# A change to a kernel

A Trainium2 kernel in raw Bass for eight cores. Each change is traced through the code before it is run; then its result is given, and at the end why.

## The inputs

From the reference program:

~~~python
kernel_name = 'mk_hybrid_d1_jaxref_1024_9a2c65'
~~~

The reference program's inputs, by name, type and shape, before any split over the cores:

~~~text
L0_attn_a_x: float32 [16, 2048, 1024]
L0_attn_a_w_q: float32 [1024, 1024]
L0_attn_a_w_k: float32 [1024, 1024]
L0_attn_a_w_v: float32 [1024, 1024]
L0_attn_a_w_o: float32 [1024, 1024]
L0_attn_b_Wqkv: float32 [1024, 3072]
L0_attn_b_bqkv: float32 [3072]
L0_attn_b_Wproj: float32 [1024, 1024]
L0_attn_b_bproj: float32 [1024]
L0_attn_b_gamma: float32 []
L0_ffn_G1_R: float32 [1, 32, 4, 32]
L0_ffn_G2_R: float32 [4, 16, 1, 16]
L0_ffn_G1_I: float32 [1, 32, 4, 32]
L0_ffn_G2_I: float32 [4, 16, 1, 16]
L0_ffn_bias_real: float32 [512]
L0_ffn_bias_imag: float32 [512]
~~~

## The kernel

This version passes the check below. Parts that the changes do not touch are left out, as marked.

~~~python
import contextlib
from math import factorial
import numpy as np
import concourse.bass as bass
import concourse.mybir as mybir
from concourse.bass_utils import run_bass_kernel_spmd
F32 = mybir.dt.float32
BF16 = mybir.dt.bfloat16
AF = mybir.ActivationFunctionType
ALU = mybir.AluOpType
AP = bass.AP
NCORE = 8
SEQ = 2
S = 2048
E = 1024
NT = 16
NPRE = 6
EPS = 1e-5
TWOPI_HI = np.float32(2 * np.pi)
D_HI = np.float32(np.float64(2 * np.pi) - np.float64(TWOPI_HI))
D_LO = np.float32(np.float64(2 * np.pi) - np.float64(TWOPI_HI) - np.float64(D_HI))
PI_HI = np.float32(np.pi)
INV2PI = np.float32(1.0 / np.float64(TWOPI_HI))
TP_A = float(np.float32(np.floor(np.float64(TWOPI_HI) * 512) / 512))
TP_B = float(np.float32(np.float64(TWOPI_HI) - np.float64(TP_A)))
TO_INT = 12582912.0
FREQ = [float(np.float32(np.float64(10000.0) ** (np.float64(i) / 32))) for i in range(32)]
CS = [float(np.float32((-1) ** k / factorial(2 * k + 1))) for k in range(11)]
CC = [float(np.float32((-1) ** k / factorial(2 * k))) for k in range(12)]
CVALS = [0.125, 0.03125, -0.5, -1.0]
ARENA = 210944
O_XT = 0
O_YQ = 32768
O_R3 = 65536
O_QK = O_R3
O_V = O_R3 + 32768
O_P = O_R3 + 57344
O_VB = O_R3
O_MQK = O_R3 + 32768
O_WVP = O_R3 + 49152
O_PT = O_R3 + 32768
O_XT4 = O_R3 + 49152
O_UREP = O_R3 + 53248
O_TQ = O_R3 + 55296
O_R4 = 135168
O_W = O_R4
O_STG = O_R4 + 24576
O_WO = O_R4
O_M = O_R4 + 16384
O_XH2 = O_R4 + 12288
O_STG2 = O_YQ + 24576
O_XS = O_R4 + 28672
O_TAB = 167936
O_XR = 184320
O_XH = 196608
O_TMP = 200704
O_R = 208896
XSLOT1 = [O_XR, O_XR + 4096, O_XR + 8192] + [O_QK + 16384 + i * 4096 for i in range(4)]
XSLOT2 = [O_YQ + i * 4096 for i in range(6)]
XSLOT = [O_XR, O_XR + 4096, O_XR + 8192, O_R3 + 65536]
XSLOTB = [O_XR, O_XR + 4096, O_XR + 8192, O_R3 + 57344, O_R3 + 61440]
class Tally:
    def __init__(self):
        self.n = {}
    def up(self, name, by=1):
        self.n[name] = self.n.get(name, 0) + by
        return self.n[name]
    def at(self, name):
        return self.n.get(name, 0)
SEMS = ("init", "bias", "xl0", "xl1", "xl2", "xl3", "xl4", "xl5", "xl6", "xe0", "xe1", "xe2", "xe3", "xe4", "xe5", "bn", "st1", "sta", "stb", "lg", "veps", "rsl", "rs1", "rsa", "rsb", "nm1", "nma", "nmb",
# ... lines 71 to 76 left out
def build_nc():
    nc = bass.Bass("TRN2", target_bir_lowering=False)
    def din(name, shape, dt=F32):
        return nc.dram_tensor(name, shape, dt, kind="ExternalInput").ap()
# ... lines 81 to 93 left out
    out_t = nc.dram_tensor("out", [SEQ, S, E], F32, kind="ExternalOutput").ap()
    xscr = nc.dram_tensor("xscr", [SEQ, S, E], F32, kind="Internal").ap()
    mscr = nc.dram_tensor("mscr", [128, 4, 1536], BF16, kind="Internal").ap()
    mqkscr = nc.dram_tensor("mqkscr", [128, 8, 1024], BF16, kind="Internal").ap()
    wvpscr = nc.dram_tensor("wvpscr", [128, 8, 1024], BF16, kind="Internal").ap()
    tabscr = nc.dram_tensor("tabscr", [2, 128, 512], F32, kind="Internal").ap()
    bbscr = nc.dram_tensor("bbscr", [1, E], F32, kind="Internal").ap()
    with contextlib.ExitStack() as es:
        def sb(name, shape, dt=F32):
            return es.enter_context(nc.sbuf_tensor(name, shape, dt))
        sem = {k: es.enter_context(nc.semaphore("s_" + k)) for k in SEMS}
# ... lines 105 to 124 left out
        ps = es.enter_context(nc.psum_tensor("ps", [128, 4096], F32))
# ... lines 126 to 128 left out
        def bv(off, n, p0=0, p1=128):
            return ar[p0:p1, off // 2:off // 2 + n]
        def fv(off, n, p0=0, p1=128):
            return ar[p0:p1, off // 2:off // 2 + 2 * n].bitcast(F32)
        def bank(b, n=512, at=0):
            return ps[:, b * 512 + at:b * 512 + at + n]
        def bankb(b):
            return psb[:, b * 1024:(b + 1) * 1024]
        def xt(c, tok, n):
            return bv(O_XT + (c * 2048 + tok) * 2, n)
        def yq(s, c, at=0, n=512):
            return bv(O_YQ + (s * 4096 + c * 512 + at) * 2, n)
        def mat(off, c, at, n):
            return bv(off + (c * 1024 + at) * 2, n)
        tq_ = [fv(O_TMP + i * 2048, 512) for i in range(4)]
        cosg, sing = fv(O_STG, 512), fv(O_STG + 2048, 512)
        twt = fv(O_P + 8192, 512)
        bprow = fv(O_R4 + 28672, 1024, 0, 1)
        bkrep = bv(O_XH + 2048, 1024)
        bvrep = bv(O_R, 1024)
        browf, browb = fv(O_TMP, 1024), fv(O_TMP + 4096, 1024)
        yraw, ysum = fv(O_XH, 512), fv(O_XH + 2048, 512)
        def stag(par, ab, off=O_STG):
            return bv(off + (par * 2 + ab) * 1024, 512)
        def front_stag(q, par, ab):
            return stag(par, ab, O_STG2 if q else O_STG)
        def x_first(q, i):
            return fv(XSLOT2[i % 6] if q else XSLOT1[i % 7], 1024)
        def xh_first(q, i):
            return (O_XH2 if q else O_XH) + i % 2 * 2048
        def sp_program(sy):
            n = Tally()
            stage = [0]
            def fence():
                stage[0] += 1
                for k in ("fPE", "fDVE", "fACT"):
                    sy.wait_ge(sem[k], stage[0])
            def shuffle(q, j):
                r = n.up("ro")
                par = (r - 1) % 2
                g, which, s = j // 8, (1 if j % 8 < 4 else 0), j % 4
                sy.wait_ge(sem["ro"], r)
                for hh in range(4):
                    base = O_QK + (((g % 2) * 2 + hh // 2) * 2 + which) * 4096 + s * 1024
                    for ab in range(1 if j < NPRE else 2):
                        p0 = (hh % 2) * 64 + ab * 32
                        sy.dma_start(out=bv(base, 512, p0, p0 + 32),
                                     in_=(front_stag(q, par, ab) if j < NPRE else stag(par, ab))[32 * hh:32 * hh + 32, :]).then_inc(sem[f"sh{par}"], 16)
            for q in range(SEQ):
                for i in range(0 if q else NT):
                    if i >= 7:
                        sy.wait_ge(sem["nm1"], i - 6)
                    sy.dma_start(out=fv(XSLOT1[i % 7], 1024), in_=x_in[q, i * 128:(i + 1) * 128, :]).then_inc(sem[f"xl{i % 7}"], 16)
                if q == 0:
                    sy.dma_start(out=bcol[:, :], in_=bcol_in[:, :]).then_inc(sem["bias"], 16)
                    sy.dma_start(out=lngc[:, :], in_=AP(gam.tensor, 0, [[0, 128], [1, 1]])).then_inc(sem["bias"], 16)
                    sy.dma_start(out=bprow[:, :], in_=bproj[0:1, :]).then_inc(sem["bprow"], 16)
                    for k, tab in ((1, sing), (0, cosg)):
                        sy.wait_ge(sem["tabg"], 2 - k)
                        sy.dma_start(out=tabscr[k], in_=tab).then_inc(sem["tabs"], 16)
                        sy.wait_ge(sem["tabs"], 16 * (2 - k))
                        for r in range(4):
                            sy.dma_start(out=fv(O_TAB + k * 8192, 2048, r * 32, r * 32 + 32),
                                         in_=AP(tabscr.tensor, k * 65536, [[512, 32], [16384, 4], [1, 512]])).then_inc(sem["tabl"], 16)
                for j in range(NPRE):
                    shuffle(q, j)
                if q == 0:
                    sy.wait_ge(sem["bbv"], 1)
                    sy.dma_start(out=bbscr[0:1, :], in_=bprow[:, :]).then_inc(sem["bbs"], 16)
                    sy.wait_ge(sem["pcv"], 16)
                    sy.dma_start(out=wvpscr[:, :, :], in_=bv(O_QK + 16384, 8192)).then_inc(sem["wvps"], 16)
                    sy.wait_ge(sem["wvps"], 16)
                for j in range(NPRE, 32):
                    shuffle(q, j)
                for par in range(2):
                    sy.wait_ge(sem[f"sh{par}"], 128 * 16 * (q + 1))
                sy.wait_ge(sem["vf"], 32 * (q + 1))
                if q == 0:
# ... lines 207 to 222 left out
                for i in range(NT):
                    sy.wait_ge(sem["pb"], q * 16 + i + 1)
                    sy.dma_start(out=xscr[q, i * 128:(i + 1) * 128, :], in_=fv(XSLOT[i % 4], 1024)).then_inc(sem[f"ss{i % 4}"], 16)
                    if i + 4 < NT:
# ... lines 227 to 244 left out
        def pool_program(g_):
            n = Tally()
            stage = [0]
            def fence():
                stage[0] += 1
                for k in ("fPE", "fDVE", "fACT"):
                    g_.wait_ge(sem[k], stage[0])
            def load_group(g):
                g_.dma_start(out=bv(O_W + (g % 2) * 12288, 6144), in_=wqkv_a[g]).then_inc(sem[f"wg{g % 2}"], 16)
            def load_mat(off, src, name):
                for h in range(4):
                    g_.dma_start(out=bv(off + h * 4096, 2048), in_=src[:, h * 2048:(h + 1) * 2048]).then_inc(sem[name], 16)
            def deviation(ab, slot):
                k, r = ab * 4 + slot * 2, ab * 2 + slot
                a = "ab"[ab]
                g_.wait_ge(sem["st" + a], n.up("st" + a))
                g_.tensor_scalar(out=rstd[:, r:r + 1], in0=mv[:, k + 1:k + 2], scalar1=float(EPS), scalar2=None,
                                 op0=ALU.add).then_inc(sem["veps"], 1)
                g_.wait_ge(sem["veps"], n.up("veps"))
                return g_.tensor_tensor(out=rstd[:, r:r + 1], in0=rstd[:, r:r + 1], in1=cpool[:, 2:3], op=ALU.pow)
            def deviation1(i):
                r = i % 4
                g_.wait_ge(sem["st1"], n.up("st1"))
                g_.tensor_scalar(out=rstd1[:, r:r + 1], in0=mv1[:, 2 * r + 1:2 * r + 2], scalar1=float(EPS), scalar2=None,
                                 op0=ALU.add).then_inc(sem["veps"], 1)
                g_.wait_ge(sem["veps"], n.up("veps"))
                g_.tensor_tensor(out=rstd1[:, r:r + 1], in0=rstd1[:, r:r + 1], in1=cpool[:, 2:3], op=ALU.pow).then_inc(sem["rsl"], 1)
                g_.wait_ge(sem["rsl"], n.up("rsl"))
                g_.tensor_scalar(out=nmr[:, r:r + 1], in0=mv1[:, 2 * r:2 * r + 1], scalar1=-1.0, scalar2=rstd1[:, r:r + 1],
                                 op0=ALU.mult, op1=ALU.mult).then_inc(sem["rs1"], 1)
            def value_ones():
                g_.memset(AP(ar, O_V // 2 + 64, [[ARENA // 2, 128], [192, 64], [1, 64]]), 1.0).then_inc(sem["vones"], 1)
# ... lines 277 to 292 left out
            for q in range(SEQ):
# ... lines 294 to 315 left out
                if q == 0:
                    g_.wait_ge(sem["qm"], NPRE)
                    g_.wait_ge(sem["nm1"], 16)
                    g_.wait_ge(sem["bb"], 1)
# ... lines 320 to 322 left out
                    for kc in range(4):
# ... lines 324 to 326 left out
                        for var in range(2):
                            acc = (real, imag)[var]
                            for c in range(4):
                                par = j % 2
                                a_, b_ = fv(O_XR + par * 4096, 512), fv(O_XR + par * 4096 + 2048, 512)
                                for jj in ((0, 1) if j == 0 else (j + 1,)):
                                    if jj < 32:
# ... lines 334 to 336 left out
                                        g_.dma_start(out=fv(o + 2048, 512), in_=bexp[vv, cc, kk * 128:(kk + 1) * 128, :]).then_inc(sem[f"mld{jj % 2}"], 16)
                                g_.wait_ge(sem[f"mld{par}"], 32 * (j // 2 + 1))
                                j += 1
                                if c == 0:
                                    g_.tensor_tensor(out=acc, in0=a_, in1=b_, op=ALU.mult).then_inc(sem["mm"], 1)
                                    g_.wait_ge(sem["mm"], n.up("mm"))
                                else:
                                    g_.tensor_tensor(out=prod, in0=a_, in1=b_, op=ALU.mult).then_inc(sem["mm"], 1)
                                    g_.wait_ge(sem["mm"], n.up("mm"))
                                    g_.tensor_tensor(out=acc, in0=acc, in1=prod, op=ALU.add).then_inc(sem["mm"], 1)
                                    g_.wait_ge(sem["mm"], n.up("mm"))
                        o1, o2, o3 = bv(O_R, 512), bv(O_R + 1024, 512), bv(O_R4 + 30720, 512)
                        if kc:
                            g_.wait_ge(sem["ms"], 48 * kc)
                        g_.tensor_copy(out=o1, in_=real).then_inc(sem["mo"], 1)
                        g_.tensor_tensor(out=prod, in0=real, in1=imag, op=ALU.add).then_inc(sem["mm"], 1)
                        g_.tensor_tensor(out=o3, in0=imag, in1=real, op=ALU.subtract).then_inc(sem["mo"], 1)
                        g_.wait_ge(sem["mm"], n.up("mm"))
                        g_.tensor_scalar(out=o2, in0=prod, scalar1=-1.0, scalar2=None, op0=ALU.mult).then_inc(sem["mo"], 1)
# ... lines 356 to 371 left out
                for i in range(NT + 2):
                    if i < NT:
                        deviation(0, i % 2).then_inc(sem["rsa"], 1)
                    if i < NT:
                        x_ = fv(XSLOT[i % 4], 1024)
                        g_.wait_ge(sem["nma"], 32 * q + i + 1)
                        g_.tensor_tensor(out=x_, in0=x_, in1=browf, op=ALU.add).then_inc(sem["pa"], 1)
                    if i >= 2:
                        x_ = fv(XSLOT[(i - 2) % 4], 1024)
                        g_.wait_ge(sem["nmb"], 16 * q + i - 1)
                        g_.tensor_tensor(out=x_, in0=x_, in1=browb, op=ALU.add).then_inc(sem["pb"], 1)
                    if 1 <= i <= NT:
                        deviation(1, (i - 1) % 2).then_inc(sem["rsb"], 1)
# ... lines 385 to 388 left out
                for i in range(NT):
# ... lines 390 to 397 left out
                    g_.wait_ge(sem["nma"], 32 * q + 16 + i + 1)
                    g_.tensor_tensor(out=x_, in0=x_, in1=browf, op=ALU.add).then_inc(sem["pa"], 1)
                    for k in ahead[1 if i < 15 else 0:]:
                        deviation1(k)
        def pe_program(t):
            n = Tally()
            stage = [0]
            def fence():
                stage[0] += 1
                t.drain().then_inc(sem["fPE"], 1)
                for k in ("fDVE", "fACT"):
                    t.wait_ge(sem[k], stage[0])
            def leave():
                stage[0] += 1
                t.drain().then_inc(sem["fPE"], 1)
            def mm(out, lhsT, rhs, c, last=7):
                return t.matmul(out, lhsT, rhs, start=(c == 0), stop=(c == last), skip_group_check=True)
            def transposes(b, slot):
                for c in range(8):
                    i = t.transpose(bankb(b)[:, c * 128:(c + 1) * 128], bv(O_XH + slot * 2048 + c * 256, 128), identb[:, :])
                return i
            def values_a(g, tile, b, half):
                for c in range(8):
                    i = mm(bank(b, 256, half * 256), xt(c, tile * 128, 128),
                           bv(O_W + (g % 2) * 12288 + 8192 + c * 512, 256), c)
                return i
            def feed_forward(xa, xsum, b, b1):
                for c in range(4):
                    mm(bank(b + 1), xa(c), bv(O_M + (c * 1536 + 1024) * 2, 512), c, 3)
                    i = mm(bank(b), xa(4 + c), bv(O_M + (c * 1536 + 512) * 2, 512), c, 3)
                i.then_inc(sem["fh"], 1)
                t.wait_ge(sem["xsu"], n.up("xsu"))
                for c in range(4):
                    i = mm(bank(b1), bv(xsum + c * 256, 128), bv(O_M + c * 3072, 512), c, 3)
                i.then_inc(sem["fm"], 1)
            def half_rope(g, j, ab, b, c):
                which, s = (1 if j < 4 else 0), j % 4
                return mm(bank(b), bv(O_W + (g % 2) * 12288 + ((which * 2 + ab) * 1024 + c * 128) * 2, 128),
                          xt(c, s * 512, 512), c)
            def first_transposes(q, i, b):
                t.wait_ge(sem["nm1"], 16 * q + i + 1)
                if q or i >= 2:
                    t.wait_ge(sem["te1"], 16 * q + (i if q else i - 1))
                for c in range(8):
                    m = t.transpose(bankb(b)[:, c * 128:(c + 1) * 128], bv(xh_first(q, i) + c * 256, 128), identb[:, :])
                m.then_inc(sem["tp1"], 1)
            def first_values(q, u):
                if u >= 2:
                    t.wait_ge(sem["va"], 8 * q + u - 1)
                b = (2 if q else 0) + u % 2
                values_a(0, 2 * u, b, 0)
                values_a(0, 2 * u + 1, b, 1).then_inc(sem["vf"], 1)
            def first_rope(q, j):
                k = n.up("qm")
                if j >= 2:
                    t.wait_ge(sem["rpm"], k - 2)
                if q and j == 1:
                    t.wait_ge(sem["xf"], 32 * q)
                for ab in range(2):
                    for c in range(8):
                        i = half_rope(0, j, ab, ((7, 6), (4, 5))[(j + q) % 2][ab], c)
                i.then_inc(sem["qm"], 1)
            def weight_product(l_, r_, u, b):
                j, h = divmod(u, 2)
                for c in range(8):
                    i = mm(bank(b), mat(l_, c, j * 128, 128), mat(r_, c, h * 512, 512), c)
                return i
            t.wait_ge(sem["init"], 2)
            for q in range(SEQ):
                if q == 0:
                    t.wait_ge(sem["wv0"], 16)
                    for i in range(NT):
                        first_transposes(0, i, 4 + i % 2)
                        if i % 2 and i >= 3:
                            t.wait_ge(sem["te1"], i - 1)
                            first_values(0, i // 2 - 1)
                    t.wait_ge(sem["te1"], 16)
                    first_values(0, 7)
                    t.wait_ge(sem["wg0"], 16 * n.up("wg0"))
                    for j in range(NPRE):
                        first_rope(0, j)
                else:
                    t.wait_ge(sem["wg0"], 16 * n.up("wg0"))
                    t.wait_ge(sem["x3"], 16)
# ... lines 482 to 485 left out
                    first_values(1, 1)
                    for j in range(1, NPRE):
                        if j == 3:
                            t.wait_ge(sem["te1"], 32)
# ... lines 490 to 496 left out
                    t.wait_ge(sem["rep"], 1)
                    for h in range(2):
                        for c in range(8):
                            i = mm(bank(h), bvrep[:, c * 128:(c + 1) * 128], mat(O_YQ + 16384, c, h * 512, 512), c)
                    i.then_inc(sem["bb"], 1)
                    for u in range(16):
                        if u % 4 == 0:
                            t.wait_ge(sem[f"pwv{u // 4}"], 16)
                        if u >= 2:
                            t.wait_ge(sem["pcv"], u - 1)
                        weight_product(O_YQ, O_YQ + 16384, u, 2 + u % 2).then_inc(sem["pcm"], 1)
                t.wait_ge(sem["va"], 8 * (q + 1))
                t.wait_ge(sem["te1"], 16 * (q + 1))
                if q == 0:
                    t.wait_ge(sem["bbv"], 1)
                    t.wait_ge(sem["pcv"], 16)
                def scores(it, kt):
                    g, pp, s = it // 8, it % 8 // 4, it % 4
                    k = q * 512 + it * 16 + kt
                    if kt == 0:
                        for par in range(2):
                            cnt = 4 * (4 * q + g) + 2 + ((s + 2 - par) // 2 if pp == 0 else 2)
                            t.wait_ge(sem[f"sh{par}"], 128 * cnt)
                    if k >= 2:
                        t.wait_ge(sem["ex"], k - 1)
                    base = O_QK + ((g % 2) * 2 + pp) * 8192
                    for hh in range(2):
                        i = t.matmul(bank(2 * (k % 2) + hh), bv(base + 4096 + kt * 256, 128, hh * 64, hh * 64 + 64),
                                     bv(base + s * 1024, 512, hh * 64, hh * 64 + 64),
                                     start=True, stop=True, tile_position=(hh * 64, 0), skip_group_check=True)
                    i.then_inc(sem["sm"], 1)
                def row_pair(banks, ops, way, start, stop):
                    for hf in range(2):
                        w = hf ^ way
                        l_, r_ = ops[w]
                        i = t.matmul(banks[w], l_[hf * 64:hf * 64 + 64, :], r_[hf * 64:hf * 64 + 64, :], start=start, stop=stop,
                                     tile_position=(hf * 64, 0), skip_group_check=True)
                    return i
                def values(it, kt, way, second):
                    g, pp = it // 8, it % 8 // 4
                    k = q * 512 + it * 16 + kt
                    if not second:
                        t.wait_ge(sem["ex"], k + 1)
                        if kt == 0:
                            t.wait_ge(sem["yn"], q * 32 + it)
                            if it == 0:
                                t.wait_ge(sem["rpm"], 32 * q + NPRE)
                            if it % 8 == 0:
                                t.wait_ge(sem["vones"], q + 1)
                                t.wait_ge(sem["va"], 8 * (q + 1))
                                if g:
                                    t.wait_ge(sem["vd"], 24 * q + 8 * g)
                    off = O_V + (g % 2) * 12288 + kt * 768 + pp * 384
                    p_ = O_P + (k % 6) * 2048
                    i = row_pair((bank(4), bank(5)), ((bv(off, 128), bv(p_, 512)), (bv(off + 128, 128), bv(p_ + 1024, 512))),
                                 way, kt == 0 and not second, kt == 15 and second)
                    return i
                def fill(it, lo, hi):
                    for k in range(lo, hi):
                        if k < 16 and NPRE + it >= 32 or k >= 16 and it >= 24:
                            return
                        way, c = k // 8 % 2, k % 8
                        if k == 0:
# ... lines 560 to 568 left out
                        if k < 16:
                            g, j = divmod(NPRE + it, 8)
                            which, s = (1 if j < 4 else 0), j % 4
                            w_ = O_W + (g % 2) * 12288 + which * 4096 + c * 256
                            x_ = xt(c, s * 512, 512)
                            i = row_pair((bank(7), bank(6)), ((bv(w_, 128), x_), (bv(w_ + 2048, 128), x_)), way, k == 0, k == 15)
                            if k == 15:
                                i.then_inc(sem["qm"], 1)
                                n.up("qm")
                        else:
                            g, j = it // 8 + 1, it % 8
                            r_ = bv(O_W + (g % 2) * 12288 + 8192 + c * 512, 256)
# ... lines 581 to 632 left out
                for i in range(NT + 3):
# ... lines 634 to 638 left out
                    if i < NT:
                        t.wait_ge(sem["xo"], 16 * q + i) if 16 * q + i else None
                        if n.at("qpm"):
                            t.wait_ge(sem["qe"], n.at("qpm"))
                        if i == 0 or i == 12:
                            t.wait_ge(sem["yt"], 32 * q + (32 if i else 31))
                        for c in range(8):
                            for h in range(2):
# ... lines 647 to 692 left out
                def tail(i, b1):
                    if 1 <= i <= NT:
                        t.wait_ge(sem["nma"], 32 * q + 16 + i)
                        t.wait_ge(sem["tea"], 32 * q + 16 + i - 1)
                        transposes(4, (i - 1) % 2).then_inc(sem["tpa"], 1)
                    if i >= 2:
                        t.wait_ge(sem["tea"], 32 * q + 16 + i - 1)
                        t.wait_ge(sem["xf"], 32 * q + 16 + i - 2)
                        if i % 4 == 3:
                            t.wait_ge(sem["eb"], 64 * q + 16 * min(i // 4 + 2, 4))
                        feed_forward(lambda c: bv(O_XT4 + (i % 2) * 2048 + c * 256, 128), O_XS + (i % 2) * 1024, 6, b1)
                for s in range(4):
# ... lines 705 to 711 left out
                    for kt in range(16):
# ... lines 713 to 717 left out
                        elif k:
                            t.wait_ge(sem["eb"], k - 1 if kt >= 2 else k)
                        for c in range(8):
                            m = mm(bank((u + 1 + kt) % 2), xt(c, kt * 128, 128), yq(s, c), c)
# ... lines 722 to 750 left out
        def dve_program(v):
            n = Tally()
            stage = [0]
            def fence():
                stage[0] += 1
                v.drain().then_inc(sem["fDVE"], 1)
                for k in ("fPE", "fACT"):
                    v.wait_ge(sem[k], stage[0])
            def stats1(q, i):
                if q:
                    v.wait_ge(sem[f"xe{i % 6}"], 16 * n.up(f"xe{i % 6}"))
                else:
                    v.wait_ge(sem[f"xl{i % 7}"], 16 * n.up(f"xl{i % 7}"))
                if i >= 4:
                    v.wait_ge(sem["nm1"], 16 * q + i - 3)
                r = i % 4
                for h in range(2):
                    v.bn_stats(out=bnst1[:, r * 12 + h * 6:r * 12 + h * 6 + 6],
                               in_=x_first(q, i)[:, h * 512:(h + 1) * 512]).then_inc(sem["bn"], 1)
                v.wait_ge(sem["bn"], n.up("bn", 2))
                v.bn_aggr(out=mv1[:, 2 * r:2 * r + 2], in_=bnst1[:, r * 12:r * 12 + 12]).then_inc(sem["st1"], 1)
            def stats(x_, ab, slot):
                for h in range(2):
                    v.bn_stats(out=bnst[:, ab * 24 + slot * 12 + h * 6:ab * 24 + slot * 12 + h * 6 + 6],
                               in_=x_[:, h * 512:(h + 1) * 512]).then_inc(sem["bn"], 1)
                v.wait_ge(sem["bn"], n.up("bn", 2))
                k = ab * 4 + slot * 2
                v.bn_aggr(out=mv[:, k:k + 2], in_=bnst[:, ab * 24 + slot * 12:ab * 24 + slot * 12 + 12]).then_inc(sem["sta" if ab == 0 else "stb"], 1)
            def norm(x_, ab, slot, xh):
                k, r = ab * 4 + slot * 2, ab * 2 + slot
                a = "ab"[ab]
                v.wait_ge(sem["rs" + a], n.up("rs" + a))
                v.tensor_scalar(out=bv(O_XH + xh * 2048, 1024), in0=x_, scalar1=mv[:, k:k + 1], scalar2=rstd[:, r:r + 1],
                                op0=ALU.subtract, op1=ALU.mult).then_inc(sem["nm" + a], 1)
            def sum_parts(out, in0, in1):
                v.tensor_tensor(out=out, in0=in0, in1=in1, op=ALU.add).then_inc(sem["xsu"], 1)
            def add_products(x_, b, b1):
                v.wait_ge(sem["fh"], n.up("fh"))
                v.tensor_tensor(out=x_, in0=ps[:, b * 512:(b + 2) * 512], in1=x_, op=ALU.add).then_inc(sem["xh"], 1)
                v.wait_ge(sem["fm"], n.up("fm"))
                v.wait_ge(sem["xh"], n.up("xh"))
                v.tensor_tensor(out=x_.rearrange("p (h c) -> p h c", h=2), in0=AP(ps, b1 * 512, [[4096, 128], [0, 2], [1, 512]]),
                                in1=x_.rearrange("p (h c) -> p h c", h=2), op=ALU.add).then_inc(sem["xf"], 1)
            def link(inst):
                inst.then_inc(sem["tv"], 1)
                v.wait_ge(sem["tv"], n.up("tv"))
            def tables():
                pos, ang, red, aux = tq_[0], tq_[1], tq_[2], tq_[3]
                v.memset(twt[0:32, 0:32], 0.0).then_inc(sem["tv"], 1)
                v.wait_ge(sem["tv"], n.up("tv"))
# ... lines 801 to 808 left out
                link(v.tensor_scalar(out=ang, in0=pos, scalar1=fcol[:, 0:1], scalar2=None, op0=ALU.mult))
                cnt = pos
                link(v.tensor_scalar(out=aux, in0=ang, scalar1=float(INV2PI) / 2048.0, scalar2=TO_INT, op0=ALU.mult, op1=ALU.add))
                link(v.tensor_scalar(out=aux, in0=aux, scalar1=-TO_INT, scalar2=None, op0=ALU.add))
                link(v.scalar_tensor_tensor(out=red, in0=aux, scalar=-2048.0 * TP_A, in1=ang, op0=ALU.mult, op1=ALU.add))
                link(v.scalar_tensor_tensor(out=red, in0=aux, scalar=-2048.0 * TP_B, in1=red, op0=ALU.mult, op1=ALU.add))
                link(v.tensor_scalar(out=cnt, in0=red, scalar1=float(INV2PI), scalar2=TO_INT, op0=ALU.mult, op1=ALU.add))
                link(v.tensor_scalar(out=cnt, in0=cnt, scalar1=-TO_INT, scalar2=None, op0=ALU.add))
                link(v.scalar_tensor_tensor(out=red, in0=cnt, scalar=-TP_A, in1=red, op0=ALU.mult, op1=ALU.add))
                link(v.scalar_tensor_tensor(out=red, in0=cnt, scalar=-TP_B, in1=red, op0=ALU.mult, op1=ALU.add))
                link(v.scalar_tensor_tensor(out=cnt, in0=aux, scalar=2048.0, in1=cnt, op0=ALU.mult, op1=ALU.add))
                link(v.scalar_tensor_tensor(out=red, in0=cnt, scalar=-float(D_HI), in1=red, op0=ALU.mult, op1=ALU.add))
                link(v.scalar_tensor_tensor(out=red, in0=cnt, scalar=-float(D_LO), in1=red, op0=ALU.mult, op1=ALU.add))
                link(v.tensor_tensor(out=aux, in0=red, in1=red, op=ALU.mult))
                stats1(0, 0)
                stats1(0, 1)
                link(v.tensor_scalar(out=sing, in0=aux, scalar1=CS[10], scalar2=None, op0=ALU.mult))
                for k in range(9, 0, -1):
                    link(v.scalar_tensor_tensor(out=sing, in0=sing, scalar=CS[k], in1=aux, op0=ALU.add, op1=ALU.mult))
                    if k % 2 == 0:
                        stats1(0, 6 - k // 2)
                v.scalar_tensor_tensor(out=sing, in0=sing, scalar=CS[0], in1=red, op0=ALU.add, op1=ALU.mult).then_inc(sem["tabg"], 1)
                link(v.tensor_scalar(out=cosg, in0=aux, scalar1=CC[11], scalar2=None, op0=ALU.mult))
                for k in range(10, 0, -1):
                    link(v.scalar_tensor_tensor(out=cosg, in0=cosg, scalar=CC[k], in1=aux, op0=ALU.add, op1=ALU.mult))
                    if k % 2 == 0:
                        stats1(0, 11 - k // 2)
                v.tensor_scalar_add(out=cosg, in0=cosg, scalar1=CC[0]).then_inc(sem["tabg"], 1)
            def rope(j, pa, pb, stg=O_STG):
                r = n.up("ro") - 1
                par, s = r % 2, j % 4
                cos_ = fv(O_TAB + s * 2048, 512)
                sin_ = fv(O_TAB + 8192 + s * 2048, 512)
                v.wait_ge(sem["qm"], r + 1)
                if r:
                    v.wait_ge(sem["ro"], r)
                v.tensor_tensor(out=tq_[0], in0=bank(pa), in1=cos_, op=ALU.mult)
                v.tensor_tensor(out=tq_[1], in0=bank(pb), in1=sin_, op=ALU.mult)
                v.tensor_tensor(out=tq_[2], in0=bank(pa), in1=sin_, op=ALU.mult)
                v.tensor_tensor(out=tq_[3], in0=bank(pb), in1=cos_, op=ALU.mult).then_inc(sem["rpm"], 1)
                v.wait_ge(sem["rpm"], r + 1)
                if r >= 2:
                    v.wait_ge(sem[f"sh{par}"], 128 * (r // 2))
                v.tensor_tensor(out=stag(par, 0, stg), in0=tq_[0], in1=tq_[1], op=ALU.subtract)
                v.tensor_tensor(out=stag(par, 1, stg), in0=tq_[2], in1=tq_[3], op=ALU.add).then_inc(sem["ro"], 1)
            v.wait_ge(sem["init"], 2)
            for q in range(SEQ):
                if q == 0:
                    tables()
                    for i in range(11, NT):
                        stats1(0, i)
                    v.wait_ge(sem["bias"], 32)
                    link(v.tensor_copy(out=bcolb[:, :], in_=bcol[:, :]))
                    v.tensor_copy(out=bvrep, in_=AP(bcolb, 16, [[24, 128], [1, 8], [0, 128]])).then_inc(sem["rep"], 1)
                    v.wait_ge(sem["tabl"], 16 * 8)
                if q:
                    v.wait_ge(sem["pa"], 32 * q)
                for j in range(NPRE):
                    rope(j, *((7, 6), (4, 5))[(j + q) % 2], O_STG2 if q else O_STG)
                if q == 0:
                    v.wait_ge(sem["bb"], 1)
                    v.wait_ge(sem["bprow"], 16)
                    v.tensor_tensor(out=bprow, in0=ps[0:1, 0:1024], in1=bprow, op=ALU.add).then_inc(sem["bbv"], 1)
                def take(it):
                    v.wait_ge(sem["av"], q * 512 + 16 * (it + 1))
                    if q * 32 + it:
                        v.wait_ge(sem["yt"], q * 32 + it)
                    v.tensor_copy(out=yraw[0:64, :], in_=bank(4)[0:64, :])
                    v.tensor_copy(out=ysum[0:64, :], in_=bank(4)[64:128, :])
                    v.tensor_copy(out=yraw[64:128, :], in_=bank(5)[64:128, :])
                    v.tensor_copy(out=ysum[64:128, :], in_=bank(5)[0:64, :]).then_inc(sem["yn"], 1)
                def scale(it):
                    g, pp, s = it // 8, it % 8 // 4, it % 4
                    v.wait_ge(sem["yn"], q * 32 + it + 1)
                    v.reciprocal(out=ysum, in_=ysum).then_inc(sem["rc"], 1)
                    v.wait_ge(sem["rc"], n.up("rc"))
                    v.tensor_tensor(out=yq(s, 2 * g + pp), in0=yraw, in1=ysum, op=ALU.mult).then_inc(sem["yt"], 1)
                for it in range(32):
                    if it:
                        take(it - 1)
                        scale(it - 1)
                    if NPRE + it < 32:
                        rope(NPRE + it, 7, 6)
                    if it < 24:
                        g, j = it // 8 + 1, it % 8
                        v.wait_ge(sem["vf"], 32 * q + 8 + it + 1)
                        off = O_V // 2 + (g % 2) * 6144 + 2 * j * 384
                        v.tensor_copy(out=AP(ar, off, [[ARENA // 2, 128], [192, 4], [128, 2], [1, 64]]),
                                      in_=AP(ps, 6 * 512, [[4096, 128], [512, 2], [1, 256]])).then_inc(sem["vd"], 1)
                take(31)
                scale(31)
                fence()
                if q == 0:
                    v.tensor_copy(out=bkrep, in_=AP(bcolb, 8, [[24, 128], [1, 8], [0, 128]])).then_inc(sem["rep"], 1)
                    v.wait_ge(sem["colm"], 1)
                    v.tensor_copy(out=qbias[:, :], in_=bank(4, 8, 0))
                    v.tensor_copy(out=ucol[:, :], in_=bank(4, 8, 8))
                    v.tensor_copy(out=c0col[:, :], in_=bank(4, 1, 16)).then_inc(sem["colv"], 1)
                for i in range(NT + 2):
                    xa = fv(XSLOT[i % 4], 1024)
                    if i < NT:
                        v.wait_ge(sem[f"xl{i % 4}"], 16 * n.up(f"xl{i % 4}"))
                        v.wait_ge(sem["om"], 16 * q + i + 1)
                        v.tensor_tensor(out=xa, in0=ps[:, 0:1024], in1=xa, op=ALU.add).then_inc(sem["xo"], 1)
                    if i >= 2:
                        if i >= 3:
# ... lines 915 to 927 left out
                    if 1 <= i <= NT:
                        xb = fv(XSLOT[(i - 1) % 4], 1024)
                        v.wait_ge(sem["pa"], 32 * q + i)
                        add_products(xb, 2, 4)
                        v.wait_ge(sem["xf"], 32 * q + i)
# ... lines 933 to 939 left out
                def sum_b(i):
                    v.wait_ge(sem["tea"], 32 * q + 16 + i + 1)
                    o = O_XT4 + (i % 2) * 2048
                    sum_parts(bv(O_XS + (i % 2) * 1024, 512), bv(o, 512), bv(o + 1024, 512))
                def add_ffn(i):
                    x_ = fv(XSLOTB[i % 5], 1024)
                    v.wait_ge(sem["pa"], 32 * q + 16 + i + 1)
                    add_products(x_, 6, (q * 68 + min((i + 3) // 4, 3) * 17) % 2)
                more = q + 1 < SEQ
                for s in range(4):
                    if more and s == 3:
                        for k in range(4):
                            stats1(q + 1, k)
                    for d in range(4):
# ... lines 954 to 959 left out
                        v.wait_ge(sem["sb"], q * 64 + s * 16 + kt + 1)
                        v.tensor_tensor(out=blk, in0=blk, in1=t_, op=ALU.add).then_inc(sem["mk1"], 1)
                        v.wait_ge(sem["mk1"], n.up("mk1"))
                        v.tensor_tensor(out=blk, in0=blk, in1=dmat[:, :], op=ALU.mult).then_inc(sem["mk1"], 1)
                        v.wait_ge(sem["mk1"], n.up("mk1"))
                        v.tensor_tensor(out=blk, in0=blk, in1=t_, op=ALU.subtract).then_inc(sem["mk"], 1)
                    if s:
                        add_ffn(4 * s - 3)
                    for qt in range(4):
# ... lines 969 to 976 left out
                        v.scalar_tensor_tensor(out=x_, in0=ps[:, 1024:2048], scalar=recb[:, i % 2:i % 2 + 1], in1=x_,
                                               op0=ALU.mult, op1=ALU.add).then_inc(sem["x3"], 1)
                        v.wait_ge(sem["x3"], 16 * q + i + 1)
                        stats(x_, 0, i % 2)
# ... lines 981 to 985 left out
                        norm(x_, 0, i % 2, i % 2)
                        if qt < 3 and i >= 2:
                            add_ffn(i - 2)
                        for k in ahead[1:]:
# ... lines 990 to 999 left out
        def act_program(c):
            n = Tally()
            stage = [0]
            def fence():
                stage[0] += 1
                c.drain().then_inc(sem["fACT"], 1)
                for k in ("fPE", "fDVE"):
                    c.wait_ge(sem[k], stage[0])
            def leave():
                stage[0] += 1
                c.drain().then_inc(sem["fACT"], 1)
                c.wait_ge(sem["fPE"], stage[0])
            def turn(ab, b, tile):
                a = "ab"[ab]
                c.wait_ge(sem["tp" + a], n.up("tp" + a))
                c.activation(out=AP(ar, O_XT // 2 + tile * 128, [[ARENA // 2, 128], [2048, 8], [1, 128]]), in_=bankb(b),
                             func=AF.Copy).then_inc(sem["te" + a], 1)
            def values_out(q, u):
                c.wait_ge(sem["vf"], 32 * q + u + 1)
                c.activation(out=AP(ar, O_V // 2 + 2 * u * 384, [[ARENA // 2, 128], [192, 4], [128, 2], [1, 64]]),
                             in_=bank((2 if q else 0) + u % 2), func=AF.Copy).then_inc(sem["va"], 1)
            def first_norm(q, i):
                r = i % 4
                c.wait_ge(sem["rs1"], 16 * q + i + 1)
                if i >= 2:
                    c.wait_ge(sem["tp1"], 16 * q + i - 1)
                c.activation(out=bv(xh_first(q, i), 1024), in_=x_first(q, i), func=AF.Identity,
                             scale=rstd1[:, r:r + 1], bias=nmr[:, r:r + 1]).then_inc(sem["nm1"], 1)
            def first_load(i):
                c.dma_start(out=x_first(1, i), in_=x_in[1, i * 128:(i + 1) * 128, :]).then_inc(sem[f"xe{i % 6}"], 16)
            def first_turn(q, i, b):
                c.wait_ge(sem["tp1"], 16 * q + i + 1)
                c.activation(out=AP(ar, O_XT // 2 + i * 128, [[ARENA // 2, 128], [2048, 8], [1, 128]]), in_=bankb(b),
                             func=AF.Copy).then_inc(sem["te1"], 1)
            def next_norm(i):
                first_norm(1, i)
                if i + 6 < NT:
                    c.wait_ge(sem["nm1"], 16 + i + 1)
                    first_load(i + 6)
            def rows_out(q, j):
                r = 32 * q + j + 1
                par, which, s = (r - 1) % 2, (1 if j < 4 else 0), j % 4
                c.wait_ge(sem["ro"], r)
                for hh in range(4):
                    p0 = (hh % 2) * 64 + 32
                    c.dma_start(out=bv(O_QK + ((hh // 2) * 2 + which) * 4096 + s * 1024, 512, p0, p0 + 32),
                                in_=front_stag(q, par, 1)[32 * hh:32 * hh + 32, :]).then_inc(sem[f"sh{par}"], 16)
            c.wait_ge(sem["init"], 2)
            for q in range(SEQ):
                if q == 0:
                    for i in range(NT + 1):
                        if i < NT:
                            first_norm(0, i)
                        if i >= 1:
                            first_turn(0, i - 1, 4 + (i - 1) % 2)
                        if i >= 4 and i % 2 == 0:
                            values_out(0, i // 2 - 2)
                    values_out(0, 7)
                    for j in range(NPRE):
                        rows_out(0, j)
                else:
                    first_turn(1, 14, 0)
                    values_out(1, 0)
                    first_turn(1, 15, 0)
                    values_out(1, 1)
                    rows_out(1, 0)
                    for j in range(1, NPRE):
                        for u in ((2,), (3,), (4,), (5, 6), (7,))[j - 1]:
                            values_out(1, u)
                        rows_out(1, j)
                    for k in (3, 4):
                        c.wait_ge(sem[f"os{k}"], 16 * 3)
                if q == 0:
                    c.wait_ge(sem["bias"], 32)
                    c.activation(out=lngc[:, :], in_=lngc[:, :], func=AF.Ln).then_inc(sem["lg"], 1)
                    c.wait_ge(sem["lg"], n.up("lg"))
                    c.wait_ge(sem["dec"], 1)
                    c.activation(out=dmat[:, :], in_=dmat[:, :], func=AF.Exp, scale=lngc[:, 0:1]).then_inc(sem["dece"], 1)
                    for u in range(16):
                        j, h = divmod(u, 2)
                        c.wait_ge(sem["pcm"], u + 1)
                        c.activation(out=bv(O_QK + 16384 + j * 2048 + h * 1024, 512), in_=bank(2 + u % 2),
                                     func=AF.Copy).then_inc(sem["pcv"], 1)
                for k in range(q * 512, (q + 1) * 512):
                    c.wait_ge(sem["sm"], k + 1)
                    if k >= 6:
                        c.wait_ge(sem["av"], k - 5)
                    b = 2 * (k % 2)
                    c.activation(out=bv(O_P + (k % 6) * 2048, 1024), in_=ps[:, b * 512:(b + 2) * 512], func=AF.Exp,
                                 scale=0.125).then_inc(sem["ex"], 1)
                leave()
                if q == 0:
                    for u in range(16):
                        c.wait_ge(sem["pcm"], 16 + u + 1)
                        c.activation(out=mat(O_MQK, u // 2, (u % 2) * 512, 512), in_=bank(u % 4), func=AF.Copy).then_inc(sem["pcv"], 1)
                for i in range(NT + 3):
                    if i >= 3:
                        turn(1, 5, i - 3)
                    if 1 <= i <= NT:
                        turn(0, 4, i - 1)
                    if i >= 3:
                        c.wait_ge(sem["vm"], n.up("vm"))
                        c.activation(out=mat(O_VB, i - 3, 0, 1024), in_=ps[:, 3072:4096], func=AF.Copy).then_inc(sem["ve"], 1)
                        if (i - 3) % 4 == 3:
                            if i == 6 and q == 0:
                                c.wait_ge(sem["colv"], 1)
                            for oc in range(8):
# ... lines 1107 to 1112 left out
                def turn_b(i):
                    c.wait_ge(sem["tpa"], n.up("tpa"))
                    c.activation(out=bv(O_XT4 + (i % 2) * 2048, 1024), in_=bankb(4), func=AF.Copy).then_inc(sem["tea"], 1)
                more = q + 1 < SEQ
                for s in range(4):
# ... lines 1118 to 1120 left out
                    for kt in range(16):
# ... lines 1122 to 1125 left out
                        c.activation(out=bv(O_PT + kt * 1024, 512), in_=bank((u + 1 + kt) % 2), func=AF.Exp,
                                     scale=0.03125).then_inc(sem["eb"], 1)
                        if more and s == 3 and kt in (9, 11):
                            next_norm(kt // 11)
                    if more and s == 2:
                        for k in range(6):
                            first_load(k)
                    if s:
                        turn_b(4 * s - 2)
                    for qt in range(4):
                        i = 4 * s + qt
                        if more and s == 3:
                            for k in range(3 * qt, 3 * qt + 3):
                                first_turn(1, k, 0)
# ... lines 1140 to 1159 left out
_NC_CACHE = {}
def _get_nc():
    if "nc" not in _NC_CACHE:
        _NC_CACHE["nc"] = build_nc()
    return _NC_CACHE["nc"]
# ... lines 1165 to 1172 left out
    def expand(G1, G2):
        t1 = np.transpose(G1[0], (1, 2, 0))
        Ae = np.broadcast_to(t1[:, :, None, :, None],
                             (4, 32, 16, 32, 16)).reshape(4, 512, 512)
        t2 = np.transpose(G2[:, :, 0, :], (0, 2, 1))
        Be = np.broadcast_to(t2[:, None, :, None, :],
                             (4, 32, 16, 32, 16)).reshape(4, 512, 512)
        return np.ascontiguousarray(Ae), np.ascontiguousarray(Be)
    AeR, BeR = expand(G1R, G2R)
    AeI, BeI = expand(G1I, G2I)
    def tiles(w):
        return np.ascontiguousarray(np.transpose(w.reshape(8, 128, -1), (1, 0, 2)).reshape(128, -1))
    def split(w, g):
        r = w.reshape(16, 32, 2, E)[4 * g:4 * g + 4]
        return [tiles(np.transpose(r[:, :, k, :].reshape(128, E))) for k in range(2)]
# ... lines 1188 to 1215 left out
~~~

## The check

Each version is built for the chip and then run in the instruction-level simulator with its race detector on. The run must end, and the outputs must be finite and agree with the reference within bounds. A version can fail by a data race, a semaphore race, a deadlock, NaN or inf, wrong values, a read of memory that it has not written, or a refusal by the build. The simulator fills memory that was never written with NaN and refuses most reads of bytes that still belong to an earlier tile. The race detector takes semaphore waits and drains, with what follows from them, as order. Queue order serves between TensorE's matmuls and transposes, except in the row-tile case below; on another engine it does not order a compute instruction's write after an earlier compute instruction's read, whatever the distance. It also counts as data races, when nothing orders them, two engines on one PSUM bank and 32-partition quadrant, reads included; two matmuls from different row tiles of one tiling mode into one bank and quadrant; and two Pool instructions in which different Q7 cores both read or both write the same 16 partitions, the cores being counted from each operand's start partition. A wait on an engine's compute instruction covers its earlier compute instructions. Most reads of SBUF or PSUM bytes last written under another tensor's name are refused, padding included.

## Change 1, to the kernel above

~~~diff
--- before.py
+++ after.py
@@ -150,8 +150,8 @@
         yraw, ysum = fv(O_XH, 512), fv(O_XH + 2048, 512)
         def stag(par, ab, off=O_STG):
             return bv(off + (par * 2 + ab) * 1024, 512)
-        def front_stag(q, par, ab):
-            return stag(par, ab, O_STG2 if q else O_STG)
+        def front_stag(q, j, ab):
+            return bv((O_STG2 + j % 4 * 2048 if q else O_P + j * 2048) + ab * 1024, 512)
         def x_first(q, i):
             return fv(XSLOT2[i % 6] if q else XSLOT1[i % 7], 1024)
         def xh_first(q, i):
@@ -173,7 +173,7 @@
                     for ab in range(1 if j < NPRE else 2):
                         p0 = (hh % 2) * 64 + ab * 32
                         sy.dma_start(out=bv(base, 512, p0, p0 + 32),
-                                     in_=(front_stag(q, par, ab) if j < NPRE else stag(par, ab))[32 * hh:32 * hh + 32, :]).then_inc(sem[f"sh{par}"], 16)
+                                     in_=(front_stag(q, j, ab) if j < NPRE else stag(par, ab))[32 * hh:32 * hh + 32, :]).then_inc(sem[f"sh{par}"], 16)
             for q in range(SEQ):
                 for i in range(0 if q else NT):
                     if i >= 7:
@@ -834,9 +834,10 @@
                     if k % 2 == 0:
                         stats1(0, 11 - k // 2)
                 v.tensor_scalar_add(out=cosg, in0=cosg, scalar1=CC[0]).then_inc(sem["tabg"], 1)
-            def rope(j, pa, pb, stg=O_STG):
+            def rope(q, j, pa, pb):
                 r = n.up("ro") - 1
                 par, s = r % 2, j % 4
+                out = [front_stag(q, j, ab) if j < NPRE else stag(par, ab) for ab in range(2)]
                 cos_ = fv(O_TAB + s * 2048, 512)
                 sin_ = fv(O_TAB + 8192 + s * 2048, 512)
                 v.wait_ge(sem["qm"], r + 1)
@@ -847,10 +848,12 @@
                 v.tensor_tensor(out=tq_[2], in0=bank(pa), in1=sin_, op=ALU.mult)
                 v.tensor_tensor(out=tq_[3], in0=bank(pb), in1=cos_, op=ALU.mult).then_inc(sem["rpm"], 1)
                 v.wait_ge(sem["rpm"], r + 1)
-                if r >= 2:
+                if q and 4 <= j < NPRE:
+                    v.wait_ge(sem[f"sh{par}"], 128 * (r // 2 - 1))
+                elif j >= NPRE + 2:
                     v.wait_ge(sem[f"sh{par}"], 128 * (r // 2))
-                v.tensor_tensor(out=stag(par, 0, stg), in0=tq_[0], in1=tq_[1], op=ALU.subtract)
-                v.tensor_tensor(out=stag(par, 1, stg), in0=tq_[2], in1=tq_[3], op=ALU.add).then_inc(sem["ro"], 1)
+                v.tensor_tensor(out=out[0], in0=tq_[0], in1=tq_[1], op=ALU.subtract)
+                v.tensor_tensor(out=out[1], in0=tq_[2], in1=tq_[3], op=ALU.add).then_inc(sem["ro"], 1)
             v.wait_ge(sem["init"], 2)
             for q in range(SEQ):
                 if q == 0:
@@ -864,7 +867,7 @@
                 if q:
                     v.wait_ge(sem["pa"], 32 * q)
                 for j in range(NPRE):
-                    rope(j, *((7, 6), (4, 5))[(j + q) % 2], O_STG2 if q else O_STG)
+                    rope(q, j, *((7, 6), (4, 5))[(j + q) % 2])
                 if q == 0:
                     v.wait_ge(sem["bb"], 1)
                     v.wait_ge(sem["bprow"], 16)
@@ -888,7 +891,7 @@
                         take(it - 1)
                         scale(it - 1)
                     if NPRE + it < 32:
-                        rope(NPRE + it, 7, 6)
+                        rope(q, NPRE + it, 7, 6)
                     if it < 24:
                         g, j = it // 8 + 1, it % 8
                         v.wait_ge(sem["vf"], 32 * q + 8 + it + 1)
@@ -1043,7 +1046,7 @@
                 for hh in range(4):
                     p0 = (hh % 2) * 64 + 32
                     c.dma_start(out=bv(O_QK + ((hh // 2) * 2 + which) * 4096 + s * 1024, 512, p0, p0 + 32),
-                                in_=front_stag(q, par, 1)[32 * hh:32 * hh + 32, :]).then_inc(sem[f"sh{par}"], 16)
+                                in_=front_stag(q, j, 1)[32 * hh:32 * hh + 32, :]).then_inc(sem[f"sh{par}"], 16)
             c.wait_ge(sem["init"], 2)
             for q in range(SEQ):
                 if q == 0:
@@ -1080,6 +1083,9 @@
                         c.wait_ge(sem["pcm"], u + 1)
                         c.activation(out=bv(O_QK + 16384 + j * 2048 + h * 1024, 512), in_=bank(2 + u % 2),
                                      func=AF.Copy).then_inc(sem["pcv"], 1)
+                if q == 0:
+                    for par in range(2):
+                        c.wait_ge(sem[f"sh{par}"], 128 * (NPRE // 2))
                 for k in range(q * 512, (q + 1) * 512):
                     c.wait_ge(sem["sm"], k + 1)
                     if k >= 6:
~~~

### Trace

1. The diff, in order.
 - `front_stag` takes j: for q=0 the staging is O_P + j·2048, for q=1 it is O_STG2 + (j%4)·2048.
 - SP `shuffle` and ACT `rows_out` read the new slots. The semaphores are still `sh{par}`.
 - DVE `rope` takes q and picks `out`. The wait `if r >= 2` on `sh{par}` becomes a wait at 128·(r//2−1) for q=1, j=4,5, and a wait at 128·(r//2) for j≥8.
 - The two `rope` call sites follow the new signature.
 - ACT gains waits on sh0 and sh1 at 128·3 = 384 before the q=0 exponentials.

2. Addresses for q=0. O_P = 65536+57344 = 122880. Six slots of 2048 bytes end at 135168, which is O_R4. O_V ends at 98304+24576 = 122880, and XSLOT1 ends at 98304. The slots are therefore exactly the P buffer, `O_P + (k % 6) * 2048`, plus `twt` at 131072 (slot 4). The dtype and the 128-partition shape match the old staging, so no operand becomes illegal.

3. Does `twt` in slot 4 collide? It is a DVE scratch in `tables`, whose use is partly left out. The many later `link` calls each wait on `tv`, and such a wait covers earlier DVE instructions. `rope(0, 4)` comes after them on the same engine. This closes on the printed `link` chain.

4. Can the exponentials overwrite staging that DMAs still read? The exp of k=0 writes slot 0. ACT first waits for sh0≥384 and sh1≥384. Before round 6, sh0 can receive only rounds 0, 2, 4 (3·128) and sh1 only rounds 1, 3, 5. Each round has 4 SP and 4 ACT DMAs of 16, so 128. The ACT wait is a full count and the P writes are safe, provided round 6 is not yet in flight. Round 6 needs `fill` on PE, whose interleaving is partly left out. No fault is shown here.

5. Rounds 6 and 7 no longer wait. They write `stag(par, ab)` at O_STG = 159744. In q=0 the earlier contents are `cosg` and `sing`, read out by DMAs that SP waits on through `tabs` before it issues the `tabl` loads; DVE waits for `tabl` at 128. In q=1 the last readers are rounds 30 and 31, and SP waits `128 * 16 * (q + 1)` for them. Round 8 waits for sh0≥512, which is rounds 0, 2, 4, 6 in full. This closes.

6. What did the removed waits also order? In the old code round r≥2 waited for 128·(r//2) before writing its staging, so two rounds of one parity were never in flight together. Round 5 (par 1) waited for sh1≥256, so rounds 1 and 3 had landed before any increment of round 5 could happen. In the new code j=2..5 in q=0 has no such wait. DVE gates round 5 only by `qm`, `ro` and `rpm`, none of which depends on a DMA completion. SP issues a round after `sem["ro"]` alone, and so does ACT.

7. Which waits count on that? `scores`, at kt=0: `cnt = 4 * (4 * q + g) + 2 + ((s + 2 - par) // 2 if pp == 0 else 2)`. For q=0, it=0 (g=0, pp=0, s=0), par 0 gives 2+1 = 3, so 384. Par 1 gives 2 + 1//2 = 2, so `sh1 >= 256`. Here rounds 1, 3 and 5 can all have been issued on sh1 already, 384 in total. Taken alone, with round 1 landed in full, round 5's increments could help to bring sh1 to 256 in place of round 3's.

8. Is PE ordered after round 3 by another path? Before `scores` PE waits for `va`, `te1`, `bbv` and `pcv`≥16. `bbv` follows the DVE ropes, which no longer wait on `sh`. `pcv` 16 comes from ACT copies placed before the added ACT waits. SP's `wvps` wait concerns another DMA. The added ACT wait of 384 precedes the exponentials, but `scores` of k=0 and k=1 do not wait for `ex`. For k≥2 the `ex` wait does bring in the ACT wait, so the later reads of round 3's keys (kt 12 to 15) are in fact ordered through ACT.

9. Taken alone, the wait itself remains inexact. Is the data of k=0 and k=1 safe? k=0 reads keys of j=0 (round 0, par 0) and queries of j=4 (round 4, par 0), covered by sh0≥384. Tile kt=1 also lies in keys s=0. The q=0 data is therefore covered, yet sh1≥256 taken alone could be met by different sets of increments with no order between them. The Trainium skill page on DMA says that two DMAs in flight sharing one semaphore can let a wait pass early, because the later DMA's engine completions fill the count. The same page says completion is not FIFO per issuing engine, so SP's issue order does not make the count exact.

10. q=1, first trips. Slots j=0..3 are 57344 to 65536, that is yq row s=3. XSLOT2 ends at 57344, so the loads do not touch them, and DVE waits for `pa`≥32 first. Round 36 (j=4) reuses slot 0 and waits for 128·(18−1) = 2176 on sh0. Sixteen q=0 rounds give 2048, so one more round, 32, is meant. Round 34 is issued without waiting for 32, so sh0 can reach 2176 from a mixture of the two. DVE can then write slot 0 while a DMA of round 32 still reads it. Round 37 has the same fault with rounds 33 and 35 on sh1. There the inexact wait also leaves a write-after-read race.

11. q=1 scores at it=0: par 1 wants 128·(16+2) = 2304, with rounds 33, 35 and 37 able to have been issued. No ACT wait exists for q=1 (`if q == 0`), so the reads of round 35's keys lose the path through ACT.

12. Weighing. Addresses, sizes and the P reuse in q=0 hold. The first fault met is PE's wait for sh1≥256 in q=0, where taken alone round 5's increments could stand in for round 3's, with no data clash there because of the ACT wait. The q=1 waits at 2176 repeat the fault and add a data race behind it. The forecast is a semaphore race, with a data race report as the second possibility.

Verdict before the run: it fails with a semaphore race (chance of passing: 5 in 100).

### Result

The version failed with a semaphore race.

~~~text
SemaphoreRace: DVE (I-24495) waits for semaphore $165 s_sh0 >= 2176, which can be met by SP (I-503) (incremented it to 2064), Activation (I-28179) (incremented it to 2080), SP (I-504) (incremented it to 2096), Activation (I-28180) (incremented it to 2112), SP (I-505) (incremented it to 2128), Activation (I-28181) (incremented it to 2144), SP (I-506) (incremented it to 2160), Activation (I-28182) (incremented it to 2176) and also by SP (I-513) (incremented it to 2192), Activation (I-28193) (incremented it to 2208), SP (I-514) (incremented it to 2224), Activation (I-28194) (incremented it to 2240), SP (I-515) (incremented it to 2256), Activation (I-28195) (incremented it to 2272), SP (I-516) (incremented it to 2288), Activation (I-28196) (incremented it to 2304): on hardware the wait may pass after either.
~~~

## Trying a fix

Step 10 found this: `s_sh0 >= 2176` is the wait of `rope(1, 4)`; the increments to 2176 are round 32's, those to 2304 round 34's. The sh1 twin needs the same full count, and step 7's wait in `scores` is made to count round 5 too.

~~~diff
--- before.py
+++ after.py
@@ -516,5 +516,5 @@
                     if kt == 0:
                         for par in range(2):
-                            cnt = 4 * (4 * q + g) + 2 + ((s + 2 - par) // 2 if pp == 0 else 2)
+                            cnt = 4 * (4 * q + g) + 2 + (max(int(g == 0), (s + 2 - par) // 2) if pp == 0 else 2)
                             t.wait_ge(sem[f"sh{par}"], 128 * cnt)
                     if k >= 2:
@@ -849,7 +849,5 @@
                 v.tensor_tensor(out=tq_[3], in0=bank(pb), in1=cos_, op=ALU.mult).then_inc(sem["rpm"], 1)
                 v.wait_ge(sem["rpm"], r + 1)
-                if q and 4 <= j < NPRE:
-                    v.wait_ge(sem[f"sh{par}"], 128 * (r // 2 - 1))
-                elif j >= NPRE + 2:
+                if q and 4 <= j < NPRE or j >= NPRE + 2:
                     v.wait_ge(sem[f"sh{par}"], 128 * (r // 2))
                 v.tensor_tensor(out=out[0], in0=tq_[0], in1=tq_[1], op=ALU.subtract)
~~~

Rounds 36 and 37 now wait for 2304, every increment their semaphore can then have. `scores` at it=0 waits for three full rounds of each parity, all of them issued without waiting for it, so neither wait can be met by a substitute nor deadlock. Rounds 6 and 7 should follow that PE wait through `qm`, though the interleaving of `fill` is left out. A data clash over `O_P` with left-out Pool or setup lines is the remaining risk. Chance of passing: 82 in 100.

The patched version passed the check.

The run confirms both edits together, neither tested alone, and not on a chip. They cure the fault: 2304 and 384 are full counts when waited for. Rounds 2 to 5 of q=0 and rounds 34 and 35 stay free; rounds 36 and 37 give up the overlap with 34 and 35. Raising `cnt` in q=1 is more order than needed, since round 37 already follows 2304. That 384 is full when waited for rests on rounds 6 and 7 following that wait through `fill`, which is partly left out.

## Why change 1 failed

The rule is in the Trainium skill's DMA page: DMAs in flight that share a semaphore can fill each other's count. The starting kernel's `if r >= 2` protected these lines, since a round's DMAs were issued only after all earlier rounds of its parity had landed. On a chip, slot 0 could be overwritten while a DMA of its first round still reads it (not run).

The trace in hindsight. Step 10 decided it, with the exact value and rounds. Step 6 is too wide: "none of which depends on a DMA completion"; `qm` follows PE's `wg0` wait on a weight load, though none depends on an `sh` completion. Step 12's "The first fault met is PE's wait for sh1≥256 in q=0" is not borne out: the message names the DVE wait in q=1. The failed run passed the q=0 PE wait, which comes long before the reported one, without a report; the patched version raises it to 384. The q=1 form of step 11 and the data race of step 10 are closed there by DVE's wait for 2304. Step 2's "XSLOT1 ends at 98304" holds only for its last four slots; the first three lie at 184320 to 196608, also clear of `O_P`. Step 4 leaned on `fill`, partly left out. Step 5's "In q=1 the last readers are rounds 30 and 31" is false: `O_M` (151552 to 163840) covers `O_STG`, and PE's `feed_forward` reads those bytes later in q=0. The order holds by another path, since `first_rope(1, 1)` waits for `xf` at 32 before PE can raise the `qm` of rounds 38 and 39.

To carry over. When a change lets more DMA rounds share one completion semaphore in flight, recount every wait on it, consumers included: each is sure to be exact if it equals the total of all rounds that can have been issued by then, or if the later rounds are issued only once that count has been reached, as in the starting kernel.
